# A change to a kernel

A Trainium2 kernel in Tile. Each change is traced through the code before it is run; then its result is given, and at the end why.

## The inputs

From the reference program:

~~~python
kernel_name = 'mk_audio_tower_d1_tok_aud1d512_c5a754'
~~~

The reference program's inputs, by name, type and shape:

~~~text
x: float32 [64, 80000]
L0_attn_Wk: float32 [512, 32]
L0_attn_bk: float32 [32]
L0_attn_Wq: float32 [512, 32]
L0_attn_bq: float32 [32]
L0_attn_Wv: float32 [512, 512]
L0_attn_bv: float32 [512]
L0_attn_set_weights: float32 [4]
L0_attn_pos_freqs: float32 [8]
L0_attn_Wg: float32 [512, 512]
L0_attn_bg: float32 [512]
L0_attn_pos_weight: float32 [1]
L0_attn_Wo: float32 [512, 512]
L0_attn_bo: float32 [512]
L0_ffn_Wg: float32 [512, 16]
L0_ffn_bg: float32 [16]
L0_ffn_We: float32 [16, 512, 512]
L0_ffn_be: float32 [16, 512]
~~~

## The kernel

This version passes the check below.

~~~python
import math
from contextlib import ExitStack
from itertools import chain
import numpy as np
import concourse.bacc as bacc
import concourse.bass as bass
import concourse.tile as tile
from concourse import mybir
from concourse._compat import with_exitstack
from concourse.bass_utils import run_bass_kernel_spmd
from concourse.masks import make_identity
F32 = mybir.dt.float32
I32 = mybir.dt.int32
AF = mybir.ActivationFunctionType
ALU = mybir.AluOpType
AX = mybir.AxisListType
B, L, D = 64, 157, 512
T_IN = 80000
P = 128
C = D // P
H = D // 2
GB = 4
NG = B // GB
LP = 160
Q = P // GB
NM = LP // Q
TAIL = NM - 1
SLOT = [0, 1, 3, 4, 2]
HT = P // 2
HN = HT + 2 * P
LT = L - Q * TAIL
SETS, PLANES = 4, 8
F = SETS * PLANES
E = 16
EPS = 1e-5
PI = math.pi
ROUND = 1.5 * 2.0**23
SEES = [(0, LP), (Q, LP), (2 * Q, LP), (2 * Q, LP), (2 * Q, 3 * Q)]
START = [sum(hi - lo for lo, hi in SEES[:n]) for n in range(NM)]
NS = sum(hi - lo for lo, hi in SEES)
ORDER = [TAIL, *range(TAIL)]
@with_exitstack
def audio_tower(ctx: ExitStack, tc: tile.TileContext, a, out):
    nc = tc.nc
    ctx.enter_context(tc.manual_schedule())
    pool = lambda name, bufs, **kw: ctx.enter_context(tc.tile_pool(name=name, bufs=bufs, **kw))
    const = pool("const", 1)
    p1 = pool("p1", 1)
    p2 = pool("p2", 2)
    small = pool("small", 8)
    ps_mm = pool("ps_mm", 3, space=bass.MemoryType.PSUM)
    ps_tr = pool("ps_tr", 2, space=bass.MemoryType.PSUM)
    def load(name, shape, src=None):
        t = const.tile(shape, F32, name=name, tag=name)
        nc.sync.dma_start(out=t, in_=a[name] if src is None else src)
        return t
    def psum():
        return ps_mm.tile([P, 2, 512], F32, tag="mm", name="mm")
    def bank():
        return ps_tr.tile([P, 512], F32, tag="tr", name="tr")
    S = [{} for _ in range(NG)]
    sub = lambda *x: nc.vector.tensor_tensor(*x, ALU.subtract)
    add = lambda *x: nc.vector.tensor_tensor(*x, ALU.add)
    def half(x, m):
        return x[:, :, HN * m : HN * (m + 1)]
    def tile_of(x, n):
        return x[..., P * SLOT[n] : P * (SLOT[n] + 1)]
    def load_half(g, m):
        if g < NG:
            if m == 0:
                S[g]["xT"] = p1.tile([P, C, 2 * HN], F32, tag="xT", name="xT", bufs=2)
            nc.sync.dma_start(out=half(S[g]["xT"], m), in_=a["frames"][g, m])
    def fold_once(g, m, engine=nc.gpsimd):
        if g < NG:
            ft = half(S[g]["xT"], m)
            even = p2.tile([P, 2, HN], F32, tag="even", name="even")
            add(even, ft[:, :2], ft[:, 2:])
            engine.tensor_tensor(ft[:, :2], ft[:, :2], ft[:, 2:], ALU.subtract)
            S[g]["even", m] = even
    def fold_twice(g, m):
        if g < NG:
            ft, even = half(S[g]["xT"], m), S[g].pop(("even", m))
            add(ft[:, 2], even[:, 0], even[:, 1])
            sub(ft[:, 3], even[:, 0], even[:, 1])
            for n in range(2):
                to, by = ft[:, n], ft[:, 1 - n]
                nc.vector.scalar_tensor_tensor(to, by, lift[:, n : n + 1], to, ALU.mult, ALU.add)
    load_half(0, 0)
    dct_e = load("dct_e", [P, 2, P])
    trig_o = load("trig_o", [P, 2, P + 1])
    lift = load("lift", [P, 2])
    load_half(0, 1)
    def load_raw(name, n):
        t = p1.tile([P, C, n], F32, tag="we", name=name, bufs=GB)
        nc.sync.dma_start(out=t, in_=a[name])
        return t
    raw_v = load_raw("wv", D)
    tables = p1.tile([P, 6, P], F32, tag="we", name="tables", bufs=GB)
    nc.sync.dma_start(out=tables, in_=a["tables"])
    raw_kq = load_raw("wkq", 2 * F)
    bv = load("bv", [P, D], a["bv"].partition_broadcast(P))
    raw_g = load_raw("wg", D)
    freqs = load("freqs", [2 * PLANES, 1])
    ptrig = load("ptrig", [2 * PLANES, 3])
    pos = load("pos", [2 * PLANES, LP])
    posw = load("posw", [P, 1], a["posw"].partition_broadcast(P))
    setw = load("setw", [2 * F, SETS], a["setw"].partition_broadcast(2 * F))
    setsel = load("setsel", [2 * F, SETS])
    hbg = load("hbg", [P, C], a["bg"])
    bkq = load("bkq", [P, 1])
    bo = load("bo", [P, D], a["bo"].partition_broadcast(P))
    hmask = load("hmask", [P, NS])
    load_half(1, 0)
    load_half(1, 1)
    wo = load("wo", [P, C, D])
    rwg = load("rwg", [P, C, Q])
    rbg = load("rbg", [P, GB, E], a["rbg"].partition_broadcast(P))
    revexp = load("revexp", [P, GB, E])
    rowbase = load("rowbase", [P, 3])
    wv = const.tile([P, C, D], F32, name="wv", tag="wv")
    wg = const.tile([P, C, D], F32, name="wg", tag="wg")
    wkq = const.tile([P, C, 2 * F], F32, name="wkq", tag="wkq")
    ident = const.tile([P, P], F32, name="ident", tag="ident")
    make_identity(nc, ident)
    mean = const.tile([P, P], F32, name="mean", tag="mean")
    nc.gpsimd.memset(mean, 1.0 / D)
    power = const.tile([P, 1], F32, name="power", tag="power")
    nc.gpsimd.memset(power, -0.5)
    quarter = const.tile([P, 1], F32, name="quarter", tag="quarter")
    nc.gpsimd.memset(quarter, PI / 2)
    def warm(n):
        ps = bank()
        for _ in range(n):
            nc.tensor.matmul(ps[:, :P], ident, ident, start=True, stop=True)
    def through_dct(raw, to, n, summed=False):
        if summed:
            total = p1.tile([P, 2, n], F32, tag="x2T", name="total")
            nc.gpsimd.tensor_tensor(total, raw[:, :2], raw[:, 2:], ALU.add)
            nc.gpsimd.tensor_tensor(total[:, 0], total[:, 0], total[:, 1], ALU.add)
            yield
        ps = bank()[:, :n]
        if summed:
            nc.tensor.matmul(ps, mean, total[:, 0], start=True, stop=True)
        else:
            for c in range(C):
                nc.tensor.matmul(ps, mean, raw[:, c], start=(c == 0), stop=(c == C - 1))
        sub(raw, raw, ps.unsqueeze(1).to_broadcast([P, C, n]))
        yield
        for k, parts in enumerate((((0, 1), (1, 3)), ((2, 1), (3, 3)), ((4, 0),), ((5, 2),))):
            if k % 2 == 0:
                ps = psum()
            for i, (table, r) in enumerate(parts):
                nc.tensor.matmul(
                    ps[:, k % 2, :n], tables[:, table], raw[:, r], start=(i == 0), stop=(i == len(parts) - 1)
                )
            if k % 2:
                nc.scalar.copy(to[:, k - 1 : k + 1], ps[:, :, :n])
                yield
    def statistics(h):
        st = small.tile([P, 6], F32, tag="st", name="st")
        nc.vector.bn_stats(st, h)
        mv = small.tile([P, 2], F32, tag="mv", name="mv")
        nc.vector.bn_aggr(mv, st)
        rstd = small.tile([P, 1], F32, tag="rstd", name="rstd")
        nc.gpsimd.tensor_scalar(rstd, mv[:, 1:2], EPS, None, ALU.add)
        nc.gpsimd.tensor_tensor(rstd, rstd, power, ALU.pow)
        shift = small.tile([P, 1], F32, tag="shift", name="shift")
        nc.gpsimd.tensor_scalar(shift, mv[:, 0:1], rstd, -1.0, ALU.mult, ALU.mult)
        return rstd, shift
    def by_tokens(ps, x, n, w):
        for c in range(C):
            nc.tensor.matmul(ps, tile_of(x[:, c], n), w[:, c, :], start=(c == 0), stop=(c == C - 1))
        return ps
    def embed(g, n):
        s = S[g]
        if n == 0:
            s["res"] = {}
            s["res2"] = []
        h = psum()
        h, odd = h[:, 0, :], h[:, 1, :].rearrange("p (n j) -> p n j", n=2)
        by_r = h.rearrange("p (j r) -> p r j", r=4)
        ft = tile_of(s["xT"], n)
        for i in range(2):
            nc.tensor.matmul(by_r[:, 2 * i, :], ft[:, 2 + i], dct_e[:, i, :], start=True, stop=True)
        for i in range(2):
            nc.tensor.matmul(odd[:, i, : P + 1], ft[:, i], trig_o[:, i, :], start=True, stop=True)
        s["h", n] = h, odd
    def embed_statistics(g, n):
        s = S[g]
        h, odd = s.pop(("h", n))
        by_r = h.rearrange("p (j r) -> p r j", r=4)
        sines = p2.tile([P, P + 1], F32, tag="sines", name="sines")
        nc.scalar.copy(sines, odd[:, 1, : P + 1])
        add(by_r[:, 1, :], odd[:, 0, :P], sines[:, :P])
        sub(by_r[:, 3, :], odd[:, 0, 1 : P + 1], sines[:, 1 : P + 1])
        rstd, shift = statistics(h)
        rstd1 = small.tile([P, 1], F32, tag="rstd1", name="rstd1")
        nc.gpsimd.tensor_scalar(rstd1, rstd, 1.0, None, ALU.add)
        s["rstd", n] = rstd
        s["st", n] = h, shift, rstd1
    def embed_res(g, n):
        s = S[g]
        h, shift, rstd1 = s.pop(("st", n))
        if n == TAIL:
            r = p1.tile([P, D], F32, tag="res_t", name="res_t", bufs=2)
        else:
            if n % 2 == 0:
                s["res2"].append(p1.tile([P, 2, D], F32, tag="res", name="res", bufs=5))
            r = s["res2"][-1][:, n % 2, :]
        nc.scalar.activation(r, h, AF.Identity, bias=shift, scale=rstd1)
        s["res"][n] = r
    def add_bo(g, n):
        r = S[g]["res"][n]
        nc.gpsimd.tensor_tensor(r, r, bo, ALU.add)
    def spread(g, n):
        s = S[g]
        tr = bank()[:, :P]
        nc.tensor.transpose(tr, s["rstd", n].to_broadcast([P, P]), ident)
        x = tile_of(s["xT"], n)
        nc.vector.tensor_tensor(x, x, tr.unsqueeze(1).to_broadcast([P, C, P]), ALU.mult)
    def quarters(w):
        return [[w[:, 2 * k : 2 * k + 2, n * H : (n + 1) * H] for n in range(2)] for k in range(2)]
    def weight_sums(w, t):
        (b11, b12), (b21, b22) = quarters(w)
        sub(t[0], b12, b11)
        yield
        sub(t[1], b22, t[0])
        yield
        sub(t[3], b21, t[1])
        yield
        sub(t[2], b22, b12)
        yield
    def factors(w, t):
        (b11, b12), (b21, b22) = quarters(w)
        return {1: b11, 2: b21, 3: b22, 4: t[3], 5: t[0], 6: t[1], 7: t[2]}
    def halves(x):
        return [[half(x, m)[:, 2 * k : 2 * k + 2] for k in range(2)] for m in range(2)]
    def alike(first, second):
        n = 2 * P
        yield first[:, :, :n], second[:, :, -n:]
        if first.shape[2] > n:
            yield first[:, :, n:], second[:, :, :-n]
    def token_sums(g, tail=True):
        n = HN if tail else 2 * P
        blocks = S[g]["blocks"]
        (a11, a12), (a21, a22) = [[y[:, :, :n] for y in blocks[0]], [y[:, :, -n:] for y in blocks[1]]]
        S[g]["sums"] = made = [
            p1.tile([P, 2, HN], F32, tag=f"sum{i}", name="sum")[:, :, :n] for i in range(4)
        ]
        for (to, x), (_, y) in zip(alike(made[0], a21), alike(made[0], a22)):
            add(to, x, y)
        yield
        sub(made[1], made[0], a11)
        yield
        for (to, y), (x, _) in zip(alike(made[2], a21), alike(a11, a21)):
            sub(to, x, y)
        yield
        sub(made[3], a12, made[1])
        yield
    def operand(g, i):
        (a11, a12), (a21, a22) = S[g]["blocks"]
        return {1: a11, 2: a12, 4: a22}[i] if i in (1, 2, 4) else S[g]["sums"][{3: 3, 5: 0, 6: 1, 7: 2}[i]]
    PRODUCTS = (1, 2, 6, 7, 5, 3, 4)
    def product(g, i, fac):
        ps = psum()[:, 0, :].rearrange("p (b n) -> p b n", b=2)
        x, w = operand(g, i), fac[i]
        lhs = x[:, :, -2 * P :] if i == 4 else x[:, :, : 2 * P]
        for b in range(2):
            for c in range(2):
                nc.tensor.matmul(
                    ps[:, b, :], lhs[:, c, P * b : P * (b + 1)], w[:, c, :], start=(c == 0), stop=(c == 1)
                )
        return ps
    def gather(i, ps, c):
        (c11, c12), (c21, c22) = c
        if i == 1:
            nc.scalar.copy(c12, ps)
        elif i == 2:
            add(c11, ps, c12)
        elif i == 7:
            for (x, to), (y, _) in zip(alike(ps, c21), alike(c12, c21)):
                add(to, x, y)
        elif i == 5:
            add(c12, ps, c12)
            for (x, to), (_, y) in zip(alike(ps, c22), alike(ps, c21)):
                add(to, x, y)
        elif i == 4:
            add(c21, ps, c21)
        else:
            add(c12, ps, c12)
    def value_buffer(g, n):
        s = S[g]
        if n == TAIL:
            s["v", n] = p1.tile([P, D], F32, tag="v_t", name="v_t")
        else:
            s["v2", n // 2] = v = p1.tile([P, 2, D], F32, tag="v", name="v", bufs=2)
            for b in range(2):
                s["v", n + b] = v[:, b, :]
    def value(g, n):
        s = S[g]
        s["vps", n] = by_tokens(psum()[:, 0, :], s["xT"], n, wv)
    def keep_value(g, n):
        s = S[g]
        if n % 2 == 0:
            value_buffer(g, n)
        ps = s.pop(("vps", n))
        if g == 0:
            nc.vector.scalar_tensor_tensor(s["v", n], ps, s["rstd", n], bv, ALU.mult, ALU.add)
        else:
            add(s["v", n], ps, bv)
    def value_product(g, i):
        S[g]["ps"] = i, product(g, i, fac_v)
    def keep_product(g):
        s = S[g]
        i, ps = s.pop("ps")
        if i == 1:
            value_buffer(g, 0)
            value_buffer(g, 2)
        gather(i, ps, [[s["v2", m][:, :, n : n + H] for n in (0, H)] for m in range(2)])
    def add_bv(g, m):
        v = S[g]["v2", m]
        nc.gpsimd.tensor_tensor(v, v, bv.unsqueeze(1).to_broadcast([P, 2, D]), ALU.add)
    sigp = const.tile([P, 1], F32, name="sigp", tag="sigp")
    sigp2 = const.tile([P, 1], F32, name="sigp2", tag="sigp2")
    wvec = const.tile([2 * F, 1], F32, name="wvec", tag="wvec")
    pf = const.tile([2 * PLANES, NM, Q], F32, name="pf", tag="pf")
    kf = const.tile([P, NM, GB, Q], F32, name="kf", tag="kf")
    qf = const.tile([P, NM, GB, Q], F32, name="qf", tag="qf")
    att = const.tile([P, 2, NS], F32, name="att", tag="att")
    share = const.tile([P, NS], F32, name="share", tag="share")
    def constants():
        nc.vector.tensor_scalar(hbg, hbg, 0.5, None, ALU.mult)
        sw = lambda name, n: small.tile([2 * F, n], F32, tag=name, name=name, bufs=1)
        mx, ex, sm, rs, pk = sw("sw1", 1), sw("sw2", SETS), sw("sw3", 1), sw("sw4", 1), sw("sw5", 1)
        nc.vector.tensor_reduce(mx, setw, AX.X, ALU.max)
        nc.vector.tensor_scalar(ex, setw, mx, None, ALU.subtract)
        nc.scalar.activation(ex, ex, AF.Exp)
        nc.scalar.activation(sigp, posw, AF.Tanh, scale=0.5)
        turns = p2.tile([2 * PLANES, LP], F32, tag="even", name="turns")
        nc.vector.tensor_scalar(turns, pos, freqs, None, ALU.mult)
        for _ in range(2):
            whole = p2.tile([2 * PLANES, LP], F32, tag="be", name="whole")
            nc.vector.tensor_scalar(whole, turns, ROUND, ROUND, ALU.add, ALU.subtract)
            rest = p2.tile([2 * PLANES, LP], F32, tag="even", name="rest")
            nc.vector.tensor_tensor(rest, turns, whole, ALU.subtract)
            turns = rest
        folded = p2.tile([2 * PLANES, LP], F32, tag="be", name="folded")
        nc.vector.scalar_tensor_tensor(folded, turns, ptrig[:, 0:1], turns, ALU.mult, ALU.max)
        nc.scalar.activation(pf, folded.rearrange("p (s t) -> p s t", t=Q), AF.Sin, bias=ptrig[:, 2:3], scale=ptrig[:, 1:2])
        nc.gpsimd.memset(kf[2 * F :], 0.0)
        nc.gpsimd.memset(qf[2 * F :], 0.0)
        yield
        nc.vector.tensor_reduce(sm, ex, AX.X, ALU.add)
        nc.vector.reciprocal(rs, sm)
        nc.vector.tensor_tensor(ex, ex, setsel, ALU.mult)
        nc.vector.tensor_reduce(pk, ex, AX.X, ALU.add)
        nc.vector.tensor_tensor(wvec, pk, rs, ALU.mult)
        nc.vector.tensor_scalar(sigp2, sigp, 1.0, None, ALU.add)
        nc.vector.tensor_scalar(sigp, sigp, 0.5, 0.5, ALU.mult, ALU.add)
        yield
        ps = bank()
        for n in range(NM):
            lo, hi = SEES[n]
            for i in range(GB):
                to = ps[Q * i : Q * (i + 1), START[n] : START[n] + hi - lo]
                nc.tensor.matmul(to, pf[:, SLOT[n]], pf[:, lo // Q : hi // Q], start=True, stop=True)
        nc.vector.scalar_tensor_tensor(share, ps[:, :NS], sigp2, hmask, ALU.mult, ALU.mult)
        yield
        rows = slice(2 * F, 2 * F + 2 * PLANES)
        for i in range(GB):
            nc.gpsimd.tensor_copy(kf[rows, :, i], pf)
            nc.vector.tensor_scalar(qf[rows, :, i], pf, sigp[: 2 * PLANES], -1.0, ALU.mult, ALU.mult)
        yield
    all_v = t_v = const.tile([P, 4, 2, H], F32, name="t_v", tag="t_v")
    t_o = const.tile([P, 4, 2, H], F32, name="t_o", tag="t_o")
    t_g = const.tile([P, 3, 2, H], F32, name="t_g", tag="t_g")
    t_g = [t_g[:, 0], t_g[:, 1], quarters(wg)[0][1], t_g[:, 2]]
    t_v, t_o = ([x[:, i] for i in range(4)] for x in (t_v, t_o))
    fac_v, fac_g, fac_o = factors(wv, t_v), factors(wg, t_g), factors(wo, t_o)
    def by_halves(ps):
        return ps[:, :, :HN]
    def project(g):
        s = S[g]
        ps = psum()[:, 0, :]
        for c in range(C):
            for k in range(2):
                nc.tensor.matmul(
                    ps[2 * F * k : 2 * F * (k + 1), :HN],
                    wkq[:, c, :],
                    half(s["xT"], k)[:, c],
                    start=(c == 0),
                    stop=(c == C - 1),
                )
        s["u"] = u = p1.tile([P, 2, HN], F32, tag="gT", name="u")
        nc.scalar.activation(u[:, 0], ps[:, :HN], AF.Tanh, bias=bkq)
    def fold_phases(g):
        u = S[g]["u"]
        nc.vector.scalar_tensor_tensor(u[:, 1], u[:, 0], -1.0, u[:, 0], ALU.mult, ALU.max)
    def phasors(g):
        u = S[g].pop("u")
        for n, to in ((0, kf), (1, qf)):
            for k in range(2):
                rows = slice(2 * F * k + F * n, 2 * F * k + F * (n + 1))
                to_k = to.rearrange("p s b t -> p (s b t)")[:, HN * k : HN * (k + 1)]
                nc.scalar.activation(to_k[F : 2 * F], u[rows, 0], AF.Sin, scale=PI)
                nc.scalar.activation(to_k[:F], u[rows, 1], AF.Sin, bias=quarter[rows], scale=-PI)
    def weigh():
        nc.vector.tensor_scalar(qf[: 2 * F], qf[: 2 * F], wvec, None, ALU.mult)
    def gate_part(g, o):
        s = S[g]
        if o == 0:
            s["gT"] = p1.tile([P, C, 2 * HN], F32, tag="gT", name="gT")
        ps = psum()
        for k in range(2):
            for c in range(C):
                nc.tensor.matmul(
                    ps[:, k, :HN],
                    wg[:, c, o * P : (o + 1) * P],
                    half(s["xT"], k)[:, c],
                    start=(c == 0),
                    stop=(c == C - 1),
                )
        to = s["gT"][:, o].rearrange("p (m t) -> p m t", m=2)
        nc.scalar.activation(to, by_halves(ps), AF.Tanh, bias=hbg[:, o : o + 1], scale=0.5)
    def gate_product(g, i):
        s = S[g]
        if i == 1:
            s["gT"] = p1.tile([P, C, 2 * HN], F32, tag="gT", name="gT")
        ps, rhs, w = psum(), operand(g, i), fac_g[i]
        for o in range(2):
            for c in range(2):
                nc.tensor.matmul(
                    ps[:, o, :HN], w[:, c, o * P : (o + 1) * P], rhs[:, c], start=(c == 0), stop=(c == 1)
                )
        part = halves(s["gT"])
        gather(i, by_halves(ps), part)
        for k, m, n in ((2, 0, 0), (5, 1, 1), (3, 0, 1), (4, 1, 0)):
            if k == i:
                for o in range(2):
                    to = part[m][n][:, o]
                    c = 2 * n + o
                    nc.scalar.activation(to, to, AF.Tanh, bias=hbg[:, c : c + 1], scale=0.5)
    def scores(g):
        ps = bank()
        for n in range(NM):
            lo, hi = SEES[n]
            for i in range(GB):
                to = ps[Q * i : Q * (i + 1), START[n] : START[n] + hi - lo]
                nc.tensor.matmul(to, kf[:, SLOT[n], i], qf[:, lo // Q : hi // Q, i], start=True, stop=True)
        nc.vector.tensor_tensor(att[:, 0], ps[:, :NS], hmask, ALU.mult)
        nc.vector.tensor_tensor(att[:, 1], att[:, 0], share, ALU.add)
    def read(g, c):
        s = S[g]
        if c % 2 == 0:
            parts = [psum(), psum()]
        else:
            parts = [psum(), bank().unsqueeze(1), bank().unsqueeze(1)]
        banks = [ps[:, b, : 2 * LP] for ps in parts for b in range(ps.shape[1])]
        for n in range(NM):
            for i in range(GB):
                q = slice(Q * i, Q * (i + 1))
                lo, hi = SEES[n]
                to = banks[i].rearrange("p (s t) -> p s t", s=2)[:, :, lo:hi]
                by = att[q, :, START[n] : START[n] + hi - lo]
                nc.tensor.matmul(
                    to, s["v", n][q, c * P : (c + 1) * P], by, start=(n == 0), stop=(n == TAIL)
                )
        i = 0
        for ps in parts:
            of = slice(i, i + ps.shape[1])
            i = of.stop
            r = ps[:, :, : 2 * LP].rearrange("p b (s n t) -> p b s n t", s=2, n=NM)
            th = s["gT"][:, c].rearrange("p (n b t) -> p b n t", n=NM, b=GB)[:, of]
            for n, op in enumerate((ALU.mult, ALU.add)):
                nc.vector.tensor_tensor(th, r[:, :, n], th, op)
    def output_product(g, i):
        s = S[g]
        ps = product(g, i, fac_o)
        (r11, r12), (r21, r22) = ([r[:, :, n : n + H] for n in (0, H)] for r in s["res2"])
        more = lambda to, x: nc.gpsimd.tensor_tensor(to, to, x, ALU.add)
        if i == 1:
            s["u"] = u = p2.tile([P, 2, H], F32, tag="u", name="u")
            nc.scalar.copy(u, ps)
        u = s["u"]
        if i in (1, 2):
            add(r11, ps, r11)
        elif i == 6:
            add(u, ps, u)
            more(r12, u)
        elif i == 5:
            add(r12, ps, r12)
            add(r22, ps, r22)
        elif i == 7:
            add(u, ps, u)
            more(r21, u)
            more(r22, u)
        elif i == 3:
            add(r12, ps, r12)
        else:
            add(r21, ps, r21)
    def output_tail(g):
        s = S[g]
        r = s["res"][TAIL]
        add(r, by_tokens(psum()[:, 0, :], s["gT"], TAIL, wo), r)
    def statistics2(g, n):
        s = S[g]
        s["st2", n] = statistics(s["res"][n])
    def normal2(g, n):
        s = S[g]
        if n == TAIL:
            x = p1.tile([P, D], F32, tag="v_t", name="x2_t")
        else:
            if n % 2 == 0:
                s["x22"] = p1.tile([P, 2, D], F32, tag="v", name="x2", bufs=2)
            x = s["x22"][:, n % 2, :]
        rstd, shift = s.pop(("st2", n))
        nc.scalar.activation(x, s["res"][n], AF.Identity, bias=shift, scale=rstd)
        s["x2", n] = x
    def turn_x2(g, n, copy=nc.scalar.copy):
        s = S[g]
        if n == TAIL:
            if g + 1 < NG:
                s["x2T"] = p1.tile([P, C, GB, LP], F32, tag="x2T", name="x2T")
            else:
                x = p1.tile([P, C, 2 * HN], F32, tag="xT", name="x2T_last", bufs=2)
                s["x2T"] = x.rearrange("p c (b t) -> p c b t", b=GB)
        x, tr = s.pop(("x2", n)), bank()
        for c in range(C):
            nc.tensor.transpose(tr[:, c * P : (c + 1) * P], x[:, c * P : (c + 1) * P], ident)
        copy(s["x2T"][:, :, :, Q * n : Q * (n + 1)], tr.rearrange("p (c b t) -> p c b t", c=C, b=GB))
    def route(g):
        s = S[g]
        s["each"] = ps = bank()
        for c in range(C):
            for b in range(GB):
                nc.tensor.matmul(
                    ps[Q * b : Q * (b + 1), :L], rwg[:, c, :], s["x2T"][:, c, b, :L], start=(c == 0), stop=(c == C - 1)
                )
    def route_sum(g):
        s = S[g]
        s["tot"] = tot = p2.tile([P, 1], F32, tag="tot", name="tot")
        nc.vector.tensor_reduce(tot, s.pop("each")[:, :L], AX.X, ALU.add)
    def route_spread(g):
        s = S[g]
        s["all"] = ps = bank()
        nc.tensor.matmul(ps[:, :P], s.pop("tot").to_broadcast([P, P]), ident, start=True, stop=True)
    t = lambda name, shape, dt=F32: p2.tile(shape, dt, tag=name, name=name)
    wide = [P, GB, E]
    over = lambda x: x.unsqueeze(2).to_broadcast(wide)
    def pick(g):
        s = S[g]
        lg = s.pop("all")[:, :P].rearrange("p (b e) -> p b e", b=GB)[:, :, :E]
        s["logit"] = logit = t("logit", wide)
        nc.vector.scalar_tensor_tensor(logit, lg, 1.0 / L, rbg, ALU.mult, ALU.add)
        s["top"] = top = t("top", [P, GB])
        nc.vector.tensor_reduce(top, logit, AX.X, ALU.max)
        score = t("score", wide)
        nc.vector.tensor_tensor(score, logit, over(top), ALU.is_equal)
        nc.vector.tensor_tensor(score, score, revexp, ALU.mult)
        s["rev"] = rev = t("rev", [P, GB])
        nc.vector.tensor_reduce(rev, score, AX.X, ALU.max)
    def fetch(g, rooms=(), parts=1):
        s = S[g]
        ws = [
            rooms[b] if b < len(rooms) else p1.tile([P, C * D], F32, tag="we", name="we", bufs=GB) for b in range(GB)
        ]
        n = C * D // parts
        of = a["we"].rearrange("r (k n) -> (r k) n", k=parts)
        for k in range(parts):
            rows = t("rows", [P, GB], I32)
            base = rowbase[:, parts + k - 1 : parts + k]
            nc.vector.tensor_scalar(rows, s["rev"], float(-P * parts), base, ALU.mult, ALU.add)
            for b in range(GB):
                nc.gpsimd.indirect_dma_start(
                    out=ws[b][:, n * k : n * (k + 1)],
                    out_offset=None,
                    in_=of,
                    in_offset=bass.IndirectOffsetOnAxis(ap=rows[:, b : b + 1], axis=0),
                )
        s["ws"] = [w.rearrange("p (c o) -> p c o", c=C) for w in ws]
    def pick_gate(g):
        s = S[g]
        logit, top, rev = (s.pop(k) for k in ("logit", "top", "rev"))
        nc.vector.tensor_tensor(logit, logit, over(top), ALU.subtract)
        nc.scalar.activation(logit, logit, AF.Exp)
        expf = t("expf", [P, 1])
        for i in range(GB):
            q = slice(Q * i, Q * (i + 1))
            nc.vector.tensor_scalar(expf[q], rev[q, i : i + 1], -1.0, float(E), ALU.mult, ALU.add)
        s["expi"] = expi = t("expi", [P, 1], I32)
        nc.vector.tensor_copy(expi, expf)
        den = t("den", [P, 1])
        for i in range(GB):
            q = slice(Q * i, Q * (i + 1))
            nc.vector.tensor_reduce(den[q], logit[q, i], AX.X, ALU.add)
        s["gate"] = gate = t("gate", [P, 1])
        nc.vector.reciprocal(gate, den)
    def bias(g):
        s = S[g]
        s["be"] = be = p2.tile([P, D], F32, tag="be", name="be")
        nc.gpsimd.indirect_dma_start(
            out=be,
            out_offset=None,
            in_=a["be"],
            in_offset=bass.IndirectOffsetOnAxis(ap=s["expi"], axis=0),
        )
    def add_bias(g, n):
        s = S[g]
        nc.vector.scalar_tensor_tensor(s["res"][n], s["be"], s["gate"], s["res"][n], ALU.mult, ALU.add)
    def expert_chunk(g, n, c, ps):
        s = S[g]
        for i in range(GB):
            nc.tensor.matmul(
                ps[Q * i : Q * (i + 1), :],
                s["x2T"][:, c, i, Q * n : Q * (n + 1)],
                s["ws"][i][:, c, :],
                start=(c == 0),
                stop=(c == C - 1),
            )
    def expert_out(g, n, ps):
        s = S[g]
        o = s["res"][n]
        nc.vector.scalar_tensor_tensor(o, ps, s["gate"], o, ALU.mult, ALU.add)
        for i in range(GB):
            for lo, hi in ((0, Q),) if n < TAIL else ((0, Q // 2), (Q // 2, LT)):
                queue = nc.sync if g + 1 < NG or i % 2 == 0 else nc.scalar
                queue.dma_start(out=out[GB * g + i, Q * n + lo : Q * n + hi, :], in_=o[Q * i + lo : Q * i + hi, :])
    def expert(g, n, between=lambda c: None):
        ps = bank() if g + 2 < NG else psum()[:, 0, :]
        for c in range(C):
            between(c)
            expert_chunk(g, n, c, ps)
        expert_out(g, n, ps)
    def first_values():
        consts = constants()
        turn_v = through_dct(raw_v, wv, D)
        turn_kq = through_dct(raw_kq, wkq, 2 * F)
        turn_g = through_dct(raw_g, wg, D, summed=True)
        def embedded(n):
            embed_statistics(0, n)
            embed_res(0, n)
        warm(20)
        for m in range(2):
            fold_once(0, m, nc.vector)
            fold_twice(0, m)
        embed(0, 0)
        embed(0, 1)
        embedded(0)
        next(turn_v)
        embed(0, 2)
        embedded(1)
        next(turn_v)
        embedded(2)
        next(turn_v)
        value(0, 0)
        embed(0, 3)
        keep_value(0, 0)
        embedded(3)
        value(0, 1)
        spread(0, 0)
        embed(0, TAIL)
        keep_value(0, 1)
        embedded(TAIL)
        next(turn_g)
        next(turn_kq)
        value(0, 2)
        spread(0, 1)
        next(turn_kq)
        next(turn_kq)
        keep_value(0, 2)
        value(0, 3)
        spread(0, 2)
        next(consts)
        keep_value(0, 3)
        value(0, TAIL)
        spread(0, 3)
        keep_value(0, TAIL)
        spread(0, TAIL)
        fold_once(1, 0)
        next(turn_g)
        project(0)
        fold_phases(0)
        next(turn_g)
        next(consts)
        fold_twice(1, 0)
        fold_once(1, 1)
        phasors(0)
        next(turn_g)
        next(consts)
        next(consts)
        weigh()
        fold_twice(1, 1)
    def first_gate():
        made = chain(weight_sums(wo, t_o), weight_sums(wv, t_v), weight_sums(wg, t_g))
        for n in range(NM):
            embed(1, n)
            embed_statistics(1, n)
            embed_res(1, n)
            add_bo(0, n)
            if n > 0:
                spread(1, n - 1)
            if n < C:
                gate_part(0, n)
                for _ in range(3):
                    next(made)
            if n == 1:
                scores(0)
        spread(1, TAIL)
        load_half(2, 0)
        load_half(2, 1)
    def project_and_values(g):
        turn_x2(g - 1, TAIL)
        project(g)
        turn_x2(g - 1, 2)
        normal2(g - 1, 0)
        normal2(g - 1, 1)
        S[g]["blocks"] = halves(S[g]["xT"])
        made = token_sums(g)
        next(made)
        turn_x2(g - 1, 3)
        fold_phases(g)
        next(made)
        value_product(g, 1)
        turn_x2(g - 1, 0)
        keep_product(g)
        next(made)
        value_product(g, 2)
        turn_x2(g - 1, 1)
        next(made)
        keep_product(g)
        value_product(g, 6)
        phasors(g)
        keep_product(g)
        fold_once(g + 1, 0)
        value_product(g, 7)
        keep_product(g)
        route(g - 1)
        route_sum(g - 1)
        value_product(g, 5)
        keep_product(g)
        route_spread(g - 1)
        pick(g - 1)
        fetch(g - 1)
        value(g, TAIL)
        weigh()
        pick_gate(g - 1)
        keep_value(g, TAIL)
        value_product(g, 3)
        keep_product(g)
        value_product(g, 4)
        fold_twice(g + 1, 0)
        keep_product(g)
    def gate(g):
        bias(g - 1)
        fold_once(g + 1, 1)
        for n, i in enumerate(PRODUCTS):
            gate_product(g, i)
            if n == 1:
                scores(g)
            elif n == 4:
                fold_twice(g + 1, 1)
    def experts_and_embedding(g):
        new = g + 1
        def embedded(n):
            embed_statistics(new, n)
            embed_res(new, n)
        add_bias(g - 1, TAIL)
        expert(g - 1, TAIL)
        embed(new, 0)
        embed(new, 1)
        embedded(0)
        embedded(1)
        add_bv(g, 0)
        add_bias(g - 1, 0)
        load_half(g + 2, 0)
        load_half(g + 2, 1)
        expert(g - 1, 0)
        embed(new, 2)
        spread(new, 0)
        embedded(2)
        spread(new, 1)
        add_bias(g - 1, 1)
        expert(g - 1, 1)
        embed(new, 3)
        embed(new, TAIL)
        spread(new, 2)
        embedded(3)
        embedded(TAIL)
        add_bv(g, 1)
        add_bias(g - 1, 2)
        expert(g - 1, 2)
        spread(new, 3)
        add_bias(g - 1, 3)
        spread(new, TAIL)
        expert(g - 1, 3)
    def attention(g):
        ahead = g + 1 < NG
        if ahead and g > 0:
            for n in range(NM):
                add_bo(g + 1, n)
        for c in range(C):
            read(g, c)
        S[g]["blocks"] = halves(S[g]["gT"])
        made = token_sums(g, tail=False)
        if g == 0:
            for n in range(NM):
                add_bo(1, n)
        for i in (1, 2, 4, 6, 7, 5, 3):
            output_product(g, i)
            if i == 1:
                next(made)
                next(made)
                output_tail(g)
                statistics2(g, TAIL)
            elif i in (2, 4):
                next(made)
                if i == 4:
                    normal2(g, TAIL)
            elif i == 5:
                for n in (2, 3):
                    statistics2(g, n)
        for n in (0, 1):
            statistics2(g, n)
        normal2(g, 2)
        normal2(g, 3)
    for g in range(NG):
        if g == 0:
            first_values()
            first_gate()
        else:
            project_and_values(g)
            gate(g)
            if g + 1 < NG:
                experts_and_embedding(g)
            else:
                add_bv(g, 0)
                add_bv(g, 1)
        attention(g)
    g = NG - 1
    add_bias(g - 1, ORDER[0])
    expert(g - 1, ORDER[0])
    turn_x2(g, TAIL, nc.vector.tensor_copy)
    turn_x2(g, 2)
    normal2(g, 0)
    turn_x2(g, 3, nc.vector.tensor_copy)
    normal2(g, 1)
    def routes(c):
        if c == 1:
            turn_x2(g, 0)
        elif c == 2:
            turn_x2(g, 1, nc.vector.tensor_copy)
        elif c == 3:
            route(g)
            route_sum(g)
    def picks(c):
        if c == 1:
            route_spread(g)
            pick(g)
    add_bias(g - 1, ORDER[1])
    expert(g - 1, ORDER[1], routes)
    add_bias(g - 1, ORDER[2])
    expert(g - 1, ORDER[2], picks)
    spare = p1.tile([P, C, 2 * HN], F32, tag="xT", name="spare", bufs=2)
    flat = [x.rearrange("p c o -> p (c o)") for x in (wv, wg, spare)]
    flat[2] = flat[2][:, : C * D]
    fetch(g, [*flat, all_v.rearrange("p i c o -> p (i c o)")], parts=2)
    pick_gate(g)
    bias(g)
    for n in (3, 4):
        add_bias(g - 1, ORDER[n])
        expert(g - 1, ORDER[n])
    banks = [ps[:, k, :] for ps in [psum() for _ in range(3)] for k in range(2)]
    for c in range(C):
        for n in range(NM):
            if c == 0:
                add_bias(g, n)
            expert_chunk(g, n, c, banks[n])
            if c == C - 1:
                expert_out(g, n, banks[n])
def _constants():
    k = np.arange(D)[:, None].astype(np.float64)
    t = np.arange(D)[None, :].astype(np.float64)
    dct = np.cos(np.pi * (2.0 * t + 1.0) * k / (2.0 * D))
    scale = np.full((D, 1), np.sqrt(2.0 / D))
    scale[0, 0] = np.sqrt(1.0 / D)
    dct = (scale * dct).astype(np.float32)
    ahead = slice(0, P)
    angle = np.pi * (2.0 * np.arange(P)[:, None] + 1.0) / (2.0 * D)
    j = np.arange(P + 1)[None, :]
    cosines = np.sqrt(2.0 / D) * np.cos(angle) * np.where(j < P, np.cos(4 * j * angle), 0.0)
    sines = np.sqrt(2.0 / D) / np.cos(angle) * np.sin(4 * j * angle)
    tables = [cosines[:, :P].T, cosines[:, 1:].T, sines[:, :P].T, -sines[:, 1:].T, dct[0::4, ahead], dct[2::4, ahead]]
    def trig(half, n, turn):
        rows = np.array([[-1.0, -turn, PI / 2]] * half + [[1.0, turn, 0.0]] * half)
        return np.tile(rows, (n, 1)).astype(np.float32)
    at = np.concatenate([np.arange(Q * n, Q * (n + 1)) for n in np.argsort(SLOT)])
    norm = 1.0 / np.sqrt(np.float64(PLANES) * (at + 1))
    causal = (np.arange(LP)[:, None] <= at[None, :]) * norm[None, :] * (at < L)[None, :]
    causal[L:] = 0.0
    masks = [causal[Q * n : Q * (n + 1), lo:hi] for n, (lo, hi) in enumerate(SEES)]
    setsel = np.tile(np.repeat(np.eye(SETS), PLANES, axis=0), (2, 1))
    f = lambda x: np.ascontiguousarray(x, dtype=np.float32)
    return {
        "dct_e": f(np.stack([dct[0::4, ahead].T, dct[2::4, ahead].T], axis=1)),
        "trig_o": f(np.stack([cosines, sines], axis=1)),
        "tables": f(np.stack(tables, axis=1)),
        "lift": f(np.concatenate([np.tan(angle), -np.sin(angle) * np.cos(angle)], axis=1)),
        "ptrig": trig(PLANES, 1, 2 * PI),
        "pos": f(np.tile(at, (2 * PLANES, 1))),
        "hmask": f(0.5 * np.tile(np.concatenate(masks, axis=1), (GB, 1))),
        "setsel": f(setsel),
        "revexp": f(np.tile(E - np.arange(E), (P, GB, 1))),
        "rowbase": f(np.stack([n * (np.arange(P) + P * E) + k for n, k in ((1, 0), (2, 0), (2, 1))], axis=1)),
    }
def _rows(w):
    return np.ascontiguousarray(w.reshape(C, P, w.shape[-1]).transpose(1, 0, 2))
def _fourths(w):
    return np.ascontiguousarray(w.reshape(P, C, w.shape[-1]))
def _frames(x):
    x = np.pad(x, [(0, 0), (0, LP * D - T_IN)]).reshape(NG, GB, NM, Q, C, P)
    x = np.stack([x[..., 0, :], x[..., 1, ::-1], x[..., 3, ::-1], x[..., 2, :]], axis=4)
    x = x[:, :, np.argsort(SLOT)].transpose(0, 5, 4, 2, 1, 3).reshape(NG, P, C, 2, HN)
    return np.ascontiguousarray(x.transpose(0, 3, 1, 2, 4))
def kernel(**inputs):
    w = {k.removeprefix("L0_"): np.asarray(v) for k, v in inputs.items()}
    wk, wq, bk, bq = (w[f"attn_{k}"] for k in ("Wk", "Wq", "bk", "bq"))
    arrays = {
        "frames": _frames(w["x"]),
        "wkq": _fourths(np.concatenate([wk, wq], axis=1)),
        "bkq": np.concatenate([bk, bq, bk, bq])[:, None],
        "setw": w["attn_set_weights"],
        "wv": _fourths(w["attn_Wv"]),
        "bv": w["attn_bv"],
        "wg": _fourths(w["attn_Wg"]),
        "bg": np.ascontiguousarray(w["attn_bg"].reshape(C, P).T),
        "freqs": np.concatenate([w["attn_pos_freqs"]] * 2)[:, None],
        "posw": w["attn_pos_weight"],
        "wo": _rows(w["attn_Wo"]),
        "bo": w["attn_bo"],
        "rwg": _rows(np.pad(w["ffn_Wg"], [(0, 0), (0, Q - E)])),
        "rbg": np.tile(w["ffn_bg"], (GB, 1)),
        "we": np.ascontiguousarray(w["ffn_We"].reshape(E, C, P, D).transpose(0, 2, 1, 3)).reshape(
            E * P, C * D
        ),
        "be": w["ffn_be"],
        **_constants(),
    }
    nc = bacc.Bacc("TRN2", target_bir_lowering=False, num_devices=1)
    aps = {
        k: nc.dram_tensor(f"in_{k}", v.shape, mybir.dt.from_np(v.dtype), kind="ExternalInput").ap()
        for k, v in arrays.items()
    }
    out = nc.dram_tensor("out", (B, L, D), F32, kind="ExternalOutput").ap()
    with tile.TileContext(nc) as tc:
        audio_tower(tc, aps, out)
    r = run_bass_kernel_spmd(nc, [{f"in_{k}": v for k, v in arrays.items()}], core_ids=[0])
    return r.results[0]["out"]
~~~

## The check

Each version is built for the chip and then run in the instruction-level simulator with its race detector on. The run must end, and the outputs must be finite and agree with the reference within bounds. A version can fail by a data race, a semaphore race, a deadlock, NaN or inf, wrong values, a read of memory that it has not written, or a refusal by the build. The simulator fills memory that was never written with NaN and refuses most reads of bytes that still belong to an earlier tile. Tile gives a tile its slot at its first write; tiles of one tag take their slots in the order in which the code first writes them, while other ready work may be reordered; a deadlock over slots is found when the kernel is built.

## Change 1, to the kernel above

~~~diff
--- before.py
+++ after.py
@@ -197,6 +197,7 @@
         rstd1 = small.tile([P, 1], F32, tag="rstd1", name="rstd1")
         nc.gpsimd.tensor_scalar(rstd1, rstd, 1.0, None, ALU.add)
         s["rstd", n] = rstd
+        s["room", n] = odd.rearrange("p n j -> p (n j)")[:, :P]
         s["st", n] = h, shift, rstd1
     def embed_res(g, n):
         s = S[g]
@@ -214,7 +215,7 @@
         nc.gpsimd.tensor_tensor(r, r, bo, ALU.add)
     def spread(g, n):
         s = S[g]
-        tr = bank()[:, :P]
+        tr = s.pop(("room", n)) if g > 1 else bank()[:, :P]
         nc.tensor.transpose(tr, s["rstd", n].to_broadcast([P, P]), ident)
         x = tile_of(s["xT"], n)
         nc.vector.tensor_tensor(x, x, tr.unsqueeze(1).to_broadcast([P, C, P]), ALU.mult)
@@ -492,8 +493,8 @@
             add(r22, ps, r22)
         elif i == 7:
             add(u, ps, u)
+            more(r22, u)
             more(r21, u)
-            more(r22, u)
         elif i == 3:
             add(r12, ps, r12)
         else:
@@ -768,31 +769,36 @@
         expert(g - 1, TAIL)
         embed(new, 0)
         embed(new, 1)
-        embedded(0)
-        embedded(1)
+        embed_statistics(new, 0)
+        embed_statistics(new, 1)
+        add_bias(g - 1, 0)
+        embed_res(new, 0)
+        embed_res(new, 1)
         add_bv(g, 0)
-        add_bias(g - 1, 0)
         load_half(g + 2, 0)
         load_half(g + 2, 1)
         expert(g - 1, 0)
+        spread(new, 0)
+        spread(new, 1)
         embed(new, 2)
-        spread(new, 0)
-        embedded(2)
-        spread(new, 1)
+        embed_statistics(new, 2)
+        embed_res(new, 2)
         add_bias(g - 1, 1)
+        add_bv(g, 1)
         expert(g - 1, 1)
         embed(new, 3)
         embed(new, TAIL)
+        embed_statistics(new, 3)
         spread(new, 2)
-        embedded(3)
-        embedded(TAIL)
-        add_bv(g, 1)
+        embed_statistics(new, TAIL)
+        embed_res(new, 3)
+        embed_res(new, TAIL)
         add_bias(g - 1, 2)
         expert(g - 1, 2)
         spread(new, 3)
         add_bias(g - 1, 3)
+        expert(g - 1, 3)
         spread(new, TAIL)
-        expert(g - 1, 3)
     def attention(g):
         ahead = g + 1 < NG
         if ahead and g > 0:
@@ -805,16 +811,16 @@
         if g == 0:
             for n in range(NM):
                 add_bo(1, n)
-        for i in (1, 2, 4, 6, 7, 5, 3):
+        for i in (1, 2, 6, 7, 4, 5, 3):
             output_product(g, i)
             if i == 1:
                 next(made)
                 next(made)
                 output_tail(g)
                 statistics2(g, TAIL)
-            elif i in (2, 4):
+            elif i in (2, 6):
                 next(made)
-                if i == 4:
+                if i == 6:
                     normal2(g, TAIL)
             elif i == 5:
                 for n in (2, 3):
@@ -869,7 +875,7 @@
     for n in (3, 4):
         add_bias(g - 1, ORDER[n])
         expert(g - 1, ORDER[n])
-    banks = [ps[:, k, :] for ps in [psum() for _ in range(3)] for k in range(2)]
+    banks = [*(psum()[:, 0, :] for _ in range(3)), bank(), bank()]
     for c in range(C):
         for n in range(NM):
             if c == 0:
~~~

### Trace

1. The hunks, in order.
 - `embed_statistics` stores `s["room", n]`, the first 128 columns of the odd half (second bank) of an `mm` tile.
 - `spread` transposes into that room for g > 1, otherwise into a `tr` bank.
 - In `output_product`, the two Pool adds of i = 7 swap.
 - `experts_and_embedding` reorders `embed_res`, `add_bias`, `add_bv`, `spread` and `expert(g - 1, 3)`. It touches tags `mm`, `tr`, `res`, `res_t` and `rstd`.
 - The output product order becomes 1, 2, 6, 7, 4, 5, 3, with the third and fourth `next(made)` after i = 2 and i = 6.
 - The final `banks` become three `mm` tiles (bank 0 of each) plus two `tr` tiles.

2. Shape of the room. `h[:, 1, :]` is [128, 512] and is viewed as [128, 2, 256] with steps 256 and 1. The merge `p n j -> p (n j)` is contiguous and gives 512 columns; `[:, :P]` gives [128, 128] fp32 inside one bank. `tr.unsqueeze(1).to_broadcast([P, C, P])` sees the same shape as before. TensorE writes PSUM, and VectorE reads one PSUM input and one SBUF input. All of this is legal.

3. Who has the key? For new = 2 to 15, each n in 0..4 runs `embed_statistics(new, n)` before `spread(new, n)`: 0 and 1 before both spreads; 2 before its spread; 3, then `spread(new, 2)`, then TAIL; 3 and TAIL spread later. Groups 0 and 1 store rooms that are never popped. That is only a Python reference, since a slot's release depends on accesses.

4. Does the transpose destroy live data? The odd half is read by `nc.scalar.copy(sines, odd[:, 1, : P + 1])` and by the `add`/`sub` on `odd[:, 0, ...]`. All are traced before the transpose and lie on the same tile, so the write waits for them as a tracked WAR. `h`, still read by `embed_res`, is bank 0 of the tile, while the transpose is in bank 1. The Trainium skill's PSUM page confines the clearing of `has_written` to the bank written, and a collision also needs the same bank. `h` is safe on both counts. All 128 columns by 128 partitions are written before VectorE reads them.

5. Slots of `mm` (3). In `experts_and_embedding(1)`, `expert(0, n)` has 0 + 2 < 16 and takes `bank()`; in (2), 1 + 2 = 3 < 16 does too. Only embeds take `mm` there. Call them A (n = 0), B (1), C (2), D (3), E (TAIL).
 - D reuses A. A's last accesses are `embed_res(new, 0)` and the multiply of `spread(new, 0)`, both earlier in the code on their engines.
 - E reuses B, closed in the same way by `spread(new, 1)` ahead of `embed(new, 2)`.
 - In attention, `read` takes C, D and E in turn. Spreads 2, 3 and TAIL all precede it on TensorE.
 With the old position of `spread(new, 1)`, after `embed(new, 2)`, C would still have had the third slot. No slot waits on a later TensorE instruction.

6. Slots of `res` (5). Groups 0, 1 and 2 take t0,t1; t2,t3; t4,t5. `embed_res(2, 2)` first writes t5, needing t0, which `expert(0, 1)` still uses further down. Can this close a cycle? ScalarE stops at that activation. `expert(0, 1)` needs VectorE `add_bias(0, 1)`, TensorE matmuls in a `tr` bank, the VectorE output add and SP stores. VectorE before it runs `embed_statistics(2, 2)`, whose `sines` copy sits ahead of the blocked activation on ScalarE. TensorE before it has spreads 0 and 1 and `embed(2, 2)`, which need rstd from Pool and slot C only. SP has `load_half(3, *)`, which needs group 1's xT; its last readers are the gate products, already past. Pool's moved `add_bv(1, 1)` needs only finished value products. Nothing waits on the stopped activation, so t0 is released.
 For g = 2, t6 takes t1 (finished by `expert(0, 3)`) and t7 takes t2 by the same argument. After the block, `sines` of 3 and TAIL and then `embed_res` of 3 and TAIL follow on ScalarE, needing D and E, which hang on A and B only.

7. `res_t` (2): group 2's tile takes group 0's, whose last user is `expert(g - 1, TAIL)` at the start of the block. `rstd`, `shift` and `rstd1` have 8 slots each; at most five embeds are pending, and the five tiles from `statistics2` are already consumed by `normal2`. No shortage.

8. Does `spread` scale xT before an embed needs the unscaled values? `embed(new, n)` reads only `tile_of(xT, n)`, and `spread(new, n)` follows it for each n. Tiles 0 and 1 scaled before `embed(new, 2)` are disjoint columns. `spread(new, TAIL)` after `expert(g - 1, 3)` still precedes the next `project_and_values`.

9. Output products. `token_sums` yields sums 0, 1, 2, 3. After i = 1: 0 and 1 are made. After i = 2: sum 2. i = 6 uses sum 1, then sum 3 is made. i = 7 uses sum 2; 4 uses a block; 5 uses sum 0; 3 uses sum 3. Each is written before use.
 `u` is copied at 1, becomes P1 + P6 at 6 and is added to r12; at 7 it gains P7 and is added to r21 and r22. The adds of 4 (r21), 5 (r12, r22) and 3 (r12) commute with these, so sums agree up to rounding.

10. Are statistics early? After i = 5, `statistics2` reads rows 2 and 3: r21 has had 7 and 4; r22 has had 7 and 5. Complete. Rows 0 and 1 wait for i = 3. `normal2(g, TAIL)` at i = 6 uses `st2` made at i = 1, after `output_tail`. The swapped Pool adds both read the same `u` into disjoint column halves; VectorE's i = 4 add on r21 waits for Pool by tracking.

11. Final banks. Five entries match n = 0..4, each [128, 512] in its own bank, needing 3 `mm` and 2 `tr` slots. Earlier `mm` tiles end at `expert_out(g - 1, ...)`. The last `tr` tiles are `each` (read by `route_sum`) and `all` (read by `pick`), both before this. No other `bank()` or `psum()` call is made in the loop, so all five can be held together. Each group starts at c = 0 on its own quadrant × bank, so no clear touches another sum.

12. Weighing. No cycle, stale read or wrong sum was found. The riskiest new access is the transpose into the second bank of a live embed tile. It is closed by the tracked reads in `embed_statistics` before it, and by `h` being in `h[:, 0, :]`, another bank. The blocked `embed_res(new, 2)` is the nearest thing to a deadlock, and step 6 frees it. The forecast is a pass.

Verdict before the run: it passes the check (chance of passing: 88 in 100).

### Result

The version passed the check.

## Why change 1 passed

A near version deadlocked:

~~~text
DeadlockException: Deadlock detected!
Tile mm_241 (needed by I-242, InstMatmult from kernel.py::153) is waiting for a slot of tag 'mm' (without tag= or offset=, a tile's tag is its name) of pool 'ps_mm' (bufs=3); all of that tag's slots are held by mm_187, mm_192, mm_220.
Tile xT_682 (needed by I-683, InstDMACopy from kernel.py::72) is waiting for a slot of tag 'xT' (without tag= or offset=, a tile's tag is its name) of pool 'p1' (bufs=2); all of that tag's slots are held by xT_114, xT_75.
If the tiles on a line above must be live at the same time, raise bufs= for their tag or give some of them another tag.
  line 960, in kernel: with tile.TileContext(nc) as tc:
~~~

From that version to this one:

~~~diff
--- before.py
+++ after.py
@@ -216,5 +216,5 @@
     def spread(g, n):
         s = S[g]
-        tr = s.pop(("room", n))
+        tr = s.pop(("room", n)) if g > 1 else bank()[:, :P]
         nc.tensor.transpose(tr, s["rstd", n].to_broadcast([P, P]), ident)
         x = tile_of(s["xT"], n)
~~~

The easiest place to break was the three-slot `mm` tag. A transpose into `s["room", n]` keeps an embed tile held until `spread`.

`if g > 1 else bank()[:, :P]` confines this to groups 2 to 15. There only embeds take `mm` inside `experts_and_embedding`. `spread(new, 0)` and `spread(new, 1)` precede `embed(new, 3)` and `embed(new, TAIL)`, which reuse those two slots. Spreads 2, 3 and TAIL precede `read`.

The near version used the room for group 0 too. In `first_values`, `embed(0, 0)`, `embed(0, 1)` and `embed(0, 2)` fill the three slots. The second `next(turn_v)` then asks for `psum()` in `through_dct`, while `spread(0, 0)` comes later in TensorE's order. The message fits: `mm_241`, needed by a Matmult, waits on `mm_187`, `mm_192` and `mm_220`. These are likely the fourth tile and the three embeds, though it does not name them so. The `xT_682` wait, a DMA, is likely a consequence.

The rule, from the task's slot statement, the code and the message: a tile's slot is not free until its last access, so under `tc.manual_schedule()` that access must not sit behind an instruction needing the slot in the same engine's order.

The trace in hindsight. The forecast was right. Step 5 decided it, by counting the three `mm` slots through embeds A to E and the attention reads. Step 1 noted that g > 1 selects the room, but no step asked why earlier groups are excluded; the group 0 order in `first_values` was never walked, and that is where the near version stopped. Step 12 ranks bank overlap as the riskiest access, although holding the slot longer was the nearer danger. The pass settles the doubt in step 6 about the blocked `embed_res(new, 2)` as far as the build goes; nothing here was run on a chip.

To carry over. When a change reuses part of an existing PSUM tile for a later write, recount that tag's slots at every call site up to the new last access, including start-up code whose order differs from the steady loop.
